# A change to a kernel

A Trainium2 kernel in Tile. Each change is traced through the code before it is run; then its result is given, and at the end why.

## The inputs

The reference program's inputs, by name, type and shape:

~~~text
x: float32 [6250, 256]
src: int32 [200000]
dst: int32 [200000]
edge_attr_128: float32 [200000, 128]
L0_gnn_W_edge: float32 [128, 256]
L0_gnn_b_edge: float32 [256]
L0_gnn_W1: float32 [256, 256]
L0_gnn_b1: float32 [256]
L0_gnn_W2: float32 [256, 256]
L0_gnn_b2: float32 [256]
L0_gnn_eps: float32 []
L0_gnn_gamma: float32 [256]
L0_gnn_beta: float32 [256]
L1_gnn_W: float32 [4, 256, 64]
L1_gnn_att: float32 [4, 128]
~~~

## The kernel

This version passes the check below. Parts that the changes do not touch are left out, as marked.

~~~python
from contextlib import ExitStack
import concourse.bass as bass
import concourse.tile as tile
from concourse import mybir
F32 = mybir.dt.float32
F32R = mybir.dt.float32r
BF16 = mybir.dt.bfloat16
I32 = mybir.dt.int32
AF = mybir.ActivationFunctionType
OP = mybir.AluOpType
AX = mybir.AxisListType
ET = mybir.EngineType
ds = bass.ds
PSUM = bass.MemoryType.PSUM
DRAM = bass.MemoryType.DRAM
P = 128
S = 14
D = 256
H = 4
F = 64
ZW = H * (F + 1)
# ... lines 22 to 26 left out
SLOPE = 0.01
NEG = -1000.0
BIG = 1e30
# ... lines 30 to 40 stand in the diff
    return bass.AP(tensor=ap.tensor, offset=ap.offset + offset, ap=dims)
def group_starts(nsub):
    return list(range(0, nsub, S)) + [nsub]
def gnn(ctx, tc, io, N, E):
    nc = tc.nc
    NSUB = -(-E // P)
    gs = group_starts(NSUB)
    G = len(gs) - 1
    KT = max(1, sum(t >= NSUB - 24 for t in gs[1:-1]))
    GU = NSUB // S
    GB = min(XB_FROM, G)
    NB = -(-N // P)
    NW = (NB + 1) * P
    SP_ = S * P
    def groups(g):
        return range(gs[g], gs[g + 1])
    def rows(t):
        return min(P, E - t * P)
    const = ctx.enter_context(tc.tile_pool(name="const", bufs=1))
    dram = ctx.enter_context(tc.tile_pool(name="dram", bufs=1, space=DRAM))
# ... lines 61 to 65 left out
    dl_tab = dram.tile([NSUB, P], BF16, name="dl_tab")
    nc.scalar.preload_act_table_set("natural_log_exp_and_others")
    src_sb = const.tile([P, NSUB], I32, name="src_sb")
    n0 = gs[1]
# ... lines 70 to 77 stand in the diff
    nc.scalar.dma_start(gf_i, io["gfl"].partition_broadcast(P))
    consts = const.tile([P, 2 * P + 1], F32, name="consts")
    nc.scalar.dma_start(consts, io["consts"])
# ... lines 81 to 96 stand in the diff
    nc.vector.memset(ones3, 1.0)
    gf = const.tile([P, 2 * G], F32, name="gf")
    nc.vector.tensor_copy(gf, gf_i)
    first, last = gf[:, :G], gf[:, G:]
    dloc = const.tile([P, NSUB], F32, name="dloc")
    pen_f = const.tile([P, NSUB + 1], F32, name="pen_f")
    RG = 10
    parts = [(0, 1)] + [(a, min(a + RG, GU)) for a in range(1, GU, RG)]
    parts = [(gs[a], gs[b], first[:, a:b]) for a, b in parts if b <= GU]
    parts += [(gs[g], gs[g + 1], first[:, g:g + 1]) for g in range(GU, G)]
    vio = const.tile([P, 2 * len(parts) + 8], F32, name="vio")
    nc.vector.memset(vio, 0.0)
    def minus_first(out, dst_i, firsts):
        k = firsts.shape[1]
        w = dst_i.shape[1]
        nc.vector.tensor_tensor(out.rearrange("p (g s) -> p g s", g=k), dst_i.rearrange("p (g s) -> p g s", g=k),
                                firsts.unsqueeze(2).to_broadcast([P, k, w // k]), op=OP.subtract)
    def positions(r, pool):
        c0, c1, firsts = parts[r]
        dst_i = pool.tile([P, RG * S], I32, tag="dst_i", name="dst_i")[:, :c1 - c0]
        nc.sync.dma_start(dst_i, io["dst_p"][:, c0:c1])
        yield
        yield
        minus_first(dloc[:, c0:c1], dst_i, firsts)
    def order(r, pool):
        c0, c1, _ = parts[r]
# ... lines 123 to 187 left out
    def tables(psum, wk):
        nc.vector.memset(negs, -BIG)
        nc.vector.tensor_scalar(gout, gf_i[:1, :G], float(N - P), None, op0=OP.min)
        nc.vector.tensor_copy(oidx, fpart[:, G - KT:])
        v0 = 2 * len(parts)
        dg = wk.tile([P, G], F32, tag="hw", name="dg")
        if G > 1:
            nc.vector.tensor_sub(dg[:, :G - 1], first[:, 1:], first[:, :G - 1])
            nc.vector.tensor_scalar(dg[:, :G - 1], dg[:, :G - 1], float(P), None, op0=OP.is_gt)
            nc.vector.tensor_reduce(vio[:, v0:v0 + 1], dg[:, :G - 1], axis=AX.X, op=OP.max)
        if G > KT:
            nc.vector.tensor_scalar(vio[:, v0 + 1:v0 + 2], first[:, G - KT - 1:G - KT], float(N - P), None,
                                    op0=OP.is_gt)
        nc.vector.tensor_scalar(vio[:, v0 + 2:v0 + 3], first[:, G - 1:], float(N - P), None, op0=OP.is_lt)
        nc.vector.tensor_scalar(dg[:, :G], nbs, float(P), None, op0=OP.is_gt)
        nc.vector.tensor_reduce(vio[:, v0 + 3:v0 + 4], dg[:, :G], axis=AX.X, op=OP.max)
        vsum = wk.tile([P, 1], F32, tag="vsum", name="vsum")
        nc.vector.tensor_reduce(vsum, vio, axis=AX.X, op=OP.add)
        nc.sync.dma_start(wc[:, :, :D], io["W_h"].rearrange("(k p) f -> p k f", p=P))
        att = wk.tile([P, 2, D], F32, tag="tt", name="att", bufs=1)
        nc.sync.dma_start(att, io["att"].partition_broadcast(P).rearrange("p (a f) -> p a f", a=2))
        yield
        yield
        ws = wk.tile([P, D], F32, tag="ag", name="ws")
        for k in range(2):
            for a in range(2):
                nc.vector.tensor_mul(ws, wc[:, k, :D], att[:, a, :])
                nc.vector.tensor_reduce(wc[:, k, D + a * H:D + (a + 1) * H],
                                        ws.rearrange("p (h f) -> p h f", h=H), axis=AX.X, op=OP.add)
        yield
        ones_m = wk.tile([P, P], F32, tag="mk", name="ones_m")
        nc.vector.memset(ones_m, 1.0 / D)
        nc.vector.memset(wc[:, :, WX - 1:], 1.0 / D)
        pm = psum.tile([P, WX - 1], F32, tag="pt", name="pm")
        for k in range(2):
            nc.tensor.matmul(pm, ones_m, wc[:, k, :WX - 1], start=(k == 0), stop=(k == 1))
        yield
        for k in range(2):
            nc.vector.tensor_sub(wc[:, k, :WX - 1], wc[:, k, :WX - 1], pm)
        pv = psum.tile([1, 1], F32, tag="pt", name="pv")
        nc.tensor.matmul(pv, vsum, ones_m[:, :1], start=True, stop=True)
        yield
        tf = wk.tile([1, 1], F32, tag="vsum", name="tf")
        nc.vector.tensor_scalar(tf, pv, 0.0, None, op0=OP.is_gt)
        nc.vector.tensor_copy(trips, tf)
    def break_columns():
        h = NSUB // 2
        for c0, c1 in ((1, h), (h, NSUB)):
            nc.vector.tensor_tensor(pen_f[:, c0:c1], dloc[:, c0:c1], dloc[:, c0 - 1:c1 - 1], op=OP.not_equal)
            nc.vector.tensor_scalar(pen_f[:, c0:c1], pen_f[:, c0:c1], -BIG, None, op0=OP.mult)
            yield
        nc.vector.memset(pen_f[:, :GU * S].rearrange("p (g s) -> p g s", s=S)[:, :, 0], -BIG)
        for g in range(GU, G):
            nc.vector.memset(pen_f[:, gs[g]:gs[g] + 1], -BIG)
        nc.vector.memset(pen_f[:, NSUB:], -BIG)
    def break_rows(psum, wk):
        gi = wk.tile([P, 2], I32, tag="gi", name="gi", bufs=1)
        nc.vector.memset(gi, -(1 << 20))
        nc.sync.dma_start(gi[:G, :1], io["gfl"][:G].unsqueeze(1))
        if G > 1:
            nc.sync.dma_start(gi[1:G, 1:], io["gfl"][G:2 * G - 1].unsqueeze(1))
        fl = wk.tile([P, 2, G], F32, tag="fl", name="fl", bufs=1)
        whole = dloc[:, :GU * S].rearrange("p (g s) -> p g s", s=S)
        for c, e in ((0, 0), (1, S - 1)):
            nc.vector.tensor_copy(fl[:, c, :GU], whole[:, :, e])
            for g in range(GU, G):
                t = gs[g] if c == 0 else gs[g + 1] - 1
                nc.vector.tensor_copy(fl[:, c, g:g + 1], dloc[:, t:t + 1])
        pr = psum.tile([P, 2, P], F32, tag="pt", name="pr")
        for c in range(2):
            nc.tensor.transpose(pr[:G, c, :], fl[:, c, :], ident)
        yield
        gf2 = wk.tile([P, 2], F32, tag="gf2", name="gf2", bufs=1)
        nc.vector.tensor_copy(gf2, gi)
        fx = wk.tile([P, P + 1], F32, tag="fx", name="fx", bufs=1)
        lx = wk.tile([P, P + 1], F32, tag="lx", name="lx", bufs=1)
        nc.vector.memset(fx[:G, P:], BIG)
        nc.vector.tensor_copy(fx[:G, :P], pr[:G, 0])
        nc.vector.tensor_sub(lx[:G, :1], gf2[:G, 1:], gf2[:G, :1])
        nc.vector.tensor_copy(lx[:G, 1:], pr[:G, 1])
        yield
        pen = wk.tile([P, 3, P + 1], F32, tag="pen", name="pen", bufs=1)
        nc.vector.memset(pen[:G], 0.0)
        nc.vector.tensor_tensor(pen[:G, 0], fx[:G], lx[:G], op=OP.not_equal)
        nc.vector.tensor_tensor(pen[:G, 1, :P], lx[:G, 1:], lx[:G, :P], op=OP.not_equal)
        nc.vector.tensor_tensor(pen[:G, 2, :P], fx[:G, 1:], fx[:G, :P], op=OP.not_equal)
        nc.vector.tensor_scalar(pen[:G], pen[:G], -BIG, None, op0=OP.mult)
        nc.sync.dma_start(pen_tab, pen[:G].rearrange("g a p -> g (a p)"))
    def place_rows(t0, psum, wk):
        w = min(P, NSUB - t0)
# ... lines 278 to 283 stand in the diff
    def rsqrt_steps(out, var, tmp):
        nc.scalar.activation(out, var, AF.Ln, bias=eps_c)
        nc.scalar.activation(out, out, AF.Exp, scale=-0.5)
        yield
        nc.vector.tensor_mul(tmp, out, out)
        yield
        nc.vector.scalar_tensor_tensor(tmp, var, LN_EPS, tmp, op0=OP.add, op1=OP.mult)
        yield
        nc.vector.tensor_scalar(tmp, tmp, -0.5, 1.5, op0=OP.mult, op1=OP.add)
        yield
        nc.vector.tensor_mul(out, out, tmp)
    def weave(*steps):
        todo = list(steps)
        while todo:
            todo = [s_ for s_ in todo if next(s_, True) is None]
    def rsqrt(*args):
        weave(rsqrt_steps(*args))
    def split3(out, v, pool):
        r = pool.tile(list(v.shape), F32, tag="split", name="split_r")
# ... lines 303 to 312 left out
        for _ in finish_steps(o, ag, h, rstd, pool):
            pass
    def finish_steps(o, ag, h, rstd, pool):
# ... lines 316 to 318 left out
        nc.vector.scalar_tensor_tensor(rd, rd, 0.0, rd, op0=OP.is_le, op1=OP.add)
        nc.vector.reciprocal(rd, rd)
        t = pool.tile([P, D], F32, tag="fin", name="fin")
        nc.vector.tensor_tensor(t.rearrange("p (h f) -> p h f", f=F), ag[:, :, :F],
                                rd.unsqueeze(2).to_broadcast([P, H, F]), op=OP.mult)
        yield
        nc.vector.scalar_tensor_tensor(t, h, rstd, t, op0=OP.mult, op1=OP.add)
# ... lines 326 to 331 left out
        next(steps)
        yield
        weave(steps)
        nc.vector.scalar_tensor_tensor(rs[:, 1:], mv[:, :1], -1.0, rs[:, :1], op0=OP.mult, op1=OP.mult)
        nc.scalar.activation(o, t, AF.Identity, bias=rs[:, 1:], scale=rs[:, :1])
# ... lines 337 to 343 stand in the diff
    cs = list(zip(cuts, cuts[1:]))
    stat = stage.enter_context(tc.tile_pool(name="stat", bufs=1))
    def mlp(hw, h2_dst, pool, pps, parts_=(None,)):
        w = len(parts_) * P
        p1 = pps.tile([P, 2, w], F32, tag="pt", name="p1")
        r1 = pool.tile([P, 2, w], F32, tag="r1", name="r1", bufs=1)
        for m in range(2):
# ... lines 351 to 369 stand in the diff
            if part is not None:
                part(p2[:, :, cols_])
    def part_stats(g, pool):
        def part(p2):
            mk = pool.tile([P, P], F32, tag="mk", name="mk")
            nc.vector.tensor_scalar(mk, iota_r, nbs[:, g:g + 1], None, op0=OP.is_lt)
# ... lines 376 to 380 left out
            for m in range(2):
                nc.vector.scalar_tensor_tensor(pm[:, m], mk, g_mean[:, m, g:g + 1], pm[:, m],
                                               op0=OP.mult, op1=OP.subtract)
                nc.scalar.activation(pm[:, m], pm[:, m], AF.Square, accum_out=g_sq[:, m, g:g + 1])
        return part
    def edge_messages(early, width, src_cols, ea, pool, gp, pe):
        xg = gp.tile([P, 2, D], F32, tag="xg", name="xg")
# ... lines 388 to 402 left out
    def merge(m, v, s_, m_, q_, n_, total, d):
# ... lines 404 to 406 left out
        nc.vector.tensor_tensor(d, m_, m.unsqueeze(2).to_broadcast([P, 2, w]), op=OP.subtract)
        nc.vector.tensor_mul(d, d, d)
        nc.vector.tensor_tensor(d, d, n_.unsqueeze(1).to_broadcast([P, 2, w]), op=OP.mult)
        nc.vector.tensor_add(d, d, q_)
        nc.vector.tensor_reduce(v, d, axis=AX.X, op=OP.add)
    def stats_early(pool, wk):
# ... lines 413 to 415 left out
        yield
        if SG > 0:
            rn = pool.tile([P, 1], F32, name="st_rn")
            nc.vector.tensor_reduce(en[:, :1], nbs[:, :SG], axis=AX.X, op=OP.add)
# ... lines 420 to 425 left out
    def stats_of_groups(mv, mp):
        mean, var = mv[:, :, 0], mv[:, :, 1]
        for o, i in ((ST["es"], g_sum), (ST["em"], g_mean), (ST["eq"], g_sq)):
            nc.vector.tensor_copy(o[:, :, SE - G + SG:], i[:, :, SG:])
        merge(mean, var, ST["es"], ST["em"], ST["eq"], ST["en"], 1.0 / N, ST["dif"])
        nc.vector.tensor_scalar(var, var, 1.0 / N, 0.0, op0=OP.mult, op1=OP.max)
# ... lines 432 to 460 stand in the diff
                nc.vector.tensor_add(hw[:, :, 0], hw[:, :, 0], old)
            if g + 1 < G:
                end = nc.values_load(span_i[:1, g:g + 1], engines=[ET.DVE], min_val=0, max_val=P - 1,
                                     skip_runtime_bounds_check_because="the value is clamped")
                new = wk.tile([P, 2], F32, tag="carry", name="carry")
                nc.vector.tensor_scalar(new, pT[:, :, ds(end, 1)].rearrange("p k o -> p (k o)"), keep0[:, g:g + 1],
                                        None, op0=OP.mult)
# ... lines 468 to 474 stand in the diff
            if g < two and g % 2 == 0:
                HW[g + 1] = wk.tile([P, 2, 2 * P], F32, tag="hw", name="hw")
                yield from totals(g, acc, xw, HW[g + 1][:, :, :P])
                return
            hw = HW.pop(g, None)
            if hw is None:
                hw = wk.tile([P, 2, P], F32, tag="hw", name="hw1")
                yield from totals(g, acc, xw, hw)
                both = [g]
# ... lines 484 to 492 stand in the diff
            xw = wk.tile([P, D], F32, tag="xw", name="xw", bufs=3)
            nc.sync.dma_start(xw, io["x"][ds(base, P)])
            return xw
        def first_table():
            b_bc = be_bc.unsqueeze(1).to_broadcast([P, TB, D])
            whole = N // (TB * P) * TB * P
            todo = [(r0, r0 + TB * P, P, TB) for r0 in range(0, whole, TB * P)]
            for r0 in range(whole, N, P):
                todo.append((r0, min(r0 + P, N), min(P, N - r0), 1))
            loaded = []
            wide = pen_f.shape[1] >= TB * D
            for i in range(len(todo) + LEAD):
                if i < len(todo):
                    a0, a1, n, b = todo[i]
                    if wide and i % (LEAD + 1) == 0:
                        xr = pen_f[:, :TB * D].rearrange("p (b d) -> p b d", b=TB)
                    else:
                        xr = gp.tile([P, TB, D], F32, tag="xr", name="xr", bufs=LEAD + (not wide))
                    xr = xr[:n, :b]
                    nc.sync.dma_start(xr, io["x"][a0:a1].rearrange("(p b) d -> p b d", p=n))
                    loaded.append(xr)
                if i >= LEAD:
                    a0, a1, n, b = todo[i - LEAD]
                    xr = loaded.pop(0)
# ... lines 517 to 526 stand in the diff
            for t in range(t0, t1):
# ... lines 528 to 554 stand in the diff
        PT, XG, HL = {}, {}, {}
        def fetch(k):
            g, j0, w = pairs_[k]
            XG[k] = gp.tile([P, 2, D], F32, tag="xg", name="xg")
            for i in range(w):
                t = gs[g] + j0 + i
                nc.gpsimd.indirect_dma_start(
                    out=XG[k][:, i, :], out_offset=None, in_=io["x"] if g < GB else xb_tab,
                    in_offset=bass.IndirectOffsetOnAxis(ap=src_sb[:, t:t + 1], axis=0))
        def features(k):
            g, j0, w = pairs_[k]
            pt = PT[k] = pe.tile([P, 2, D], F32, tag="pe", name="pt")
            if g < GB:
                nc.tensor.matmul(pt[:, :w], ones3, bias3[:, :w], start=True, stop=False)
            for i in range(w):
                nc.tensor.matmul(pt[:, i, :], EA.pop(gs[g] + j0 + i), we_sb, start=not g < GB, stop=(not g < GB or i == w - 1))
        def sums(k):
            g, j0, w = pairs_[k]
            nc.vector.tensor_add(PT[k][:, :w], PT[k][:, :w], XG.pop(k)[:, :w])
        def upper(k):
            g, j0, w = pairs_[k]
            HL[k] = hlp.tile([P, 2, 2, D], F32R, tag="hl", name="hl")
            nc.scalar.activation(HL[k][:, :w, 0], PT[k][:, :w], AF.Relu)
        def lower(k):
            g, j0, w = pairs_[k]
            nc.vector.scalar_tensor_tensor(HL[k][:, :w, 1], PT.pop(k)[:, :w], 0.0, HL[k][:, :w, 0].bitcast(F32),
                                           op0=OP.max, op1=OP.subtract)
        def add_up(k):
            g, j0, w = pairs_[k]
            n = gs[g + 1] - gs[g]
            if j0 == 0:
                ACC[g] = pg.tile([P, 2, D], F32, tag="acc", name="acc")
            hl = HL.pop(k)
            for i in range(w):
                nc.tensor.matmul(ACC[g].rearrange("p a d -> p (a d)"), OH[g][:, j0 + i],
                                 hl[:, i].rearrange("p a d -> p (a d)"), start=(j0 + i == 0), stop=(j0 + i == n - 1))
        K = len(pairs_)
        firsts_ = [k for k in range(K) if pairs_[k][1] == 0]
        lasts_ = [k for k in range(K) if k + 1 == K or pairs_[k + 1][1] == 0]
        TG = max(0, min(G - 3, GB + len(parts) + 2))
        with tc.manual_schedule(engines={ET.DVE, ET.PE, ET.Activation, ET.SP}):
            def run(gen):
                for _ in gen:
# ... lines 598 to 629 stand in the diff
                    if g == GB - 1:
# ... lines 631 to 639 stand in the diff
                    if 1 <= k:
# ... lines 641 to 669 stand in the diff
                    step(rest)
                if g >= GB:
                    step(checks)
                if k < K and g == TG and pairs_[k][1] == 0:
                    while step(side):
# ... lines 675 to 694 stand in the diff
        nc.sync.dma_start(io["h2T"].rearrange("(k p) n -> p k n", p=P), h2T)
    def middle(h2T, stats, ahead=()):
        with ExitStack() as st:
            mp = st.enter_context(tc.tile_pool(name="mp", bufs=1))
            BB = CH // P
            yp = st.enter_context(tc.tile_pool(name="yp", bufs=2))
            zp = st.enter_context(tc.tile_pool(name="zp", bufs=1))
            sm = st.enter_context(tc.tile_pool(name="sm", bufs=3))
            pz = st.enter_context(tc.tile_pool(name="pz", bufs=4, space=PSUM))
# ... lines 704 to 715 left out
            late = [ci for ci, (c0, c1) in enumerate(cs) if not any(a0 <= c0 and c1 <= a1 for a0, a1, _ in ahead)]
# ... lines 717 to 725 left out
            def relus(ci, k):
# ... lines 727 to 729 left out
                nc.scalar.activation(M["hn", ci][:, k, :c1 - c0], h2T[:, k, c0:c1], AF.Relu,
                                     bias=sh[:, k:k + 1], scale=sc[:, k:k + 1])
# ... lines 732 to 749 left out
            def products(ci):
# ... lines 751 to 753 left out
                for b in range((c1 - c0) // P):
                    if b % 2 == 0:
                        qs.append(pz.tile([P, 2, 4 * P], F32, tag="pz", name="q"))
# ... lines 757 to 762 left out
            def tables_out(ci):
# ... lines 764 to 781 left out
                for q, j, n in two:
# ... lines 783 to 786 left out
                    for b in range(n):
                        nc.scalar.activation(zt[:, j + b, :ZW].rearrange("p (h f) -> p h f", f=F + 1)[:, :, :F],
                                             q[:, b, :D].rearrange("p (h f) -> p h f", f=F), AF.Copy,
                                             scale=rr[:, j + b:j + b + 1])
                for z0, z1 in ((c0, min(c1, N // P * P)), (max(c0, N // P * P), min(c1, N))):
                    if z1 > z0:
                        b0, n = (z0 - c0) // P, min(P, z1 - z0)
# ... lines 794 to 805 left out
            with tc.manual_schedule(engines={ET.DVE, ET.PE, ET.Activation, ET.SP}):
# ... lines 807 to 819 left out
                for i in range(nch + 3):
# ... lines 821 to 830 left out
                    next(d, None)
# ... lines 832 to 834 left out
                    if i in late and todo:
                        load(todo.pop(0))
# ... lines 837 to 840 left out
    stage.close()
    with ExitStack() as st:
        one = st.enter_context(tc.tile_pool(name="one2", bufs=1))
        ring = one.tile([P, RING * S, ZR], F32, name="ring")
        ohp = st.enter_context(tc.tile_pool(name="ohp2", bufs=2))
# ... lines 846 to 856 stand in the diff
        for i in range(3):
            d_ = one.tile([H, P + 1], F32, name=f"down{i}")
# ... lines 859 to 861 left out
            downs.append(d_)
            ups.append(u_)
        T = {"slot": 0}
        def size(g):
            return gs[g + 1] - gs[g]
# ... lines 867 to 870 left out
        def gather(g):
            n = size(g)
            slot = T["slot"] if T["slot"] + n <= RING * S else 0
            T["slot"] = slot + n
# ... lines 875 to 879 left out
            T["zg", g] = zg
        def loads(g):
# ... lines 882 to 884 left out
            dlb = ohp.tile([P, SP_], BF16, tag="dlb", name="dlb")
            nc.sync.dma_start(dlb[:, :n * P], dram_view(dl_tab, gs[g] * P, [[0, P], [1, n * P]]))
            edw = wk.tile([P, EW], F32, tag="edw", name="edw", bufs=9)
            nc.sync.dma_start(edw, ed_tab[ds(base, P)])
            T["dlb", g], T["edw", g] = dlb, edw
        def load_pen(g):
# ... lines 891 to 893 left out
            T["pen", g] = pen
        def load_h(g):
            base = nc.values_load(gf_i[:1, g:g + 1], engines=[ET.SP], min_val=0, max_val=N - 1,
                                  skip_runtime_bounds_check_because=IN_RANGE)
            hw = wk.tile([P, 2, P], F32, tag="hw", name="hw2")
            nc.sync.dma_start(hw, hT_tab.rearrange("(k p) n -> p k n", p=P)[:, :, ds(base, P)])
# ... lines 900 to 910 stand in the diff
            nc.scalar.copy(by_head(brk, g), pen_f[:, gs[g]:gs[g + 1]].unsqueeze(1).to_broadcast([P, H, n]))
            nc.scalar.copy(brk[:, H * n:H * n + 1], negs)
# ... lines 913 to 919 stand in the diff
                    yield
                nc.tensor.matmul(pd[:, j].rearrange("p h c -> p (h c)"), ohT[:, j * P:(j + 1) * P],
# ... lines 922 to 934 stand in the diff
            nc.vector.tensor_tensor_scan(out[:, :n], T["brk", g][:, :n], v[:, :n], -BIG, op0=OP.add, op1=OP.max)
        def scan_back(out, v, g):
            n = H * size(g)
            nc.vector.tensor_tensor_scan(out[:, :n][:, ::-1], T["brk", g][:, 1:n + 1][:, ::-1], v[:, :n][:, ::-1],
                                         -BIG, op0=OP.add, op1=OP.max)
        def logits(g):
            n = H * size(g)
            e = wk.tile([P, S * H], F32, tag="e", name="e")
            v = wk.tile([P, S * H], F32, tag="v", name="v")
            nc.vector.tensor_reduce(by_edge(e, g), T.pop(("pd", g))[:, :size(g)], axis=AX.X, op=OP.add)
            nc.vector.tensor_add(by_edge(e, g), by_edge(e, g), T["zg", g][:, :, ZW:])
            nc.vector.scalar_tensor_tensor(e[:, :n], e[:, :n], SLOPE, e[:, :n], op0=OP.mult, op1=OP.max)
            nc.vector.tensor_scalar(v[:, :n], e[:, :n], 0.0, NEG, op0=OP.is_equal, op1=OP.mult)
            nc.vector.tensor_add(v[:, :n], v[:, :n], e[:, :n])
            run = wk.tile([P, S * H], F32, tag="run", name="run")
# ... lines 950 to 956 stand in the diff
        def rows_between(g):
            pen, tr = T.pop(("pen", g)), T.pop(("tr", g))
            down, up = downs[g % 3], ups[g % 3]
            nc.vector.tensor_tensor_scan(down[:, 1:], pen[:, 1, :P], tr[:, 0], down[:, :1], op0=OP.add, op1=OP.max)
            nc.vector.tensor_tensor_scan(up[:, :P][:, ::-1], pen[:, 2, :P][:, ::-1], tr[:, 1][:, ::-1], -BIG,
                                         op0=OP.add, op1=OP.max)
            both = wk.tile([H, 2, P], F32, tag="both", name="both")
            nc.vector.tensor_add(both[:, 0], down[:, :P], pen[:, 0, :P])
# ... lines 965 to 972 stand in the diff
        def maxima(g):
            n, w = H * size(g), size(g)
            top, bk, v = T.pop(("top", g)), T.pop(("bk", g)), T.pop(("v", g))
            ends = by_head(top, g)[:, :, 0:w:w - 1]
            nc.vector.tensor_tensor(ends, ends, bk.rearrange("p c h -> p h c"), op=OP.max)
            run = wk.tile([P, S * H], F32, tag="run2", name="run2")
            scan_on(run, top, g)
# ... lines 980 to 986 stand in the diff
                dm = wk.tile([1, H], F32, tag="dm", name="dm")
                nc.vector.tensor_tensor(dm, bk[:1, 0], by_head(m, g)[:1, :, 0], op=OP.subtract)
                nc.scalar.activation(dm, dm, AF.Exp)
                T["dm", g] = dm
            T.pop(("brk", g))
        def weigh(g, j0, w):
            n = size(g)
            if j0 == 0:
                T["acc", g] = pa.tile([P, H, F + 1], F32, tag="acc", name="acc2")
            y = yp.tile([P, 2, H, F + 1], F32, tag="y", name="y")
            nc.vector.tensor_tensor(
                y[:, :w], T["zg", g][:, j0:j0 + w, :ZW].rearrange("p s (h f) -> p s h f", f=F + 1),
                by_edge(T["ex", g], g)[:, j0:j0 + w].unsqueeze(3).to_broadcast([P, w, H, F + 1]), op=OP.mult)
            for i in range(w):
                nc.tensor.matmul(T["acc", g].rearrange("p h f -> p (h f)"), T["oh", g][:, j0 + i, :],
                                 y[:, i].rearrange("p h f -> p (h f)"), start=(j0 + i == 0), stop=(j0 + i == n - 1))
        def carry(g):
            acc = T["acc", g]
            if g > 0:
                pcs = wk.tile([1, ZW], F32, tag="pcs", name="pcs")
                nc.scalar.copy(pcs, T.pop(("pc", g - 1)))
# ... lines 1008 to 1021 left out
            yield from finish_steps(o, T.pop(("acc", g)), px, T.pop(("edw", g))[:, EW - 1:], wk)
# ... lines 1023 to 1038 left out
        def run(gen):
            for _ in gen:
                pass
        def step(queue):
            while queue:
                if next(queue[0], True) is None:
                    return
                queue.pop(0)
        with tc.manual_schedule(engines={ET.DVE, ET.PE, ET.Activation, ET.SP}):
# ... lines 1048 to 1057 left out
            for i in range(G + 2):
                work = summed(i)
                units = [(g, *u) for g in work for u in pairs(g)]
                hots = [onehots(g) for g in summed(i + 1)]
                outs = [leave(g) for g in summed(i - 1) if ("acc", g) in T]
# ... lines 1063 to 1077 left out
                def some(k, parts=True):
                    for _ in range(min(k, len(units))):
                        weigh(*units.pop(0))
                        if parts:
                            next(parts_, None)
                if i == G - 1 and i > turn + 1:
                    for j in range(len(units)):
                        some(1)
                        if j % 2:
                            step(outs)
                        else:
                            step(hots)
                    while outs or hots:
                        step(outs)
                        step(hots)
                    logits(i)
                    out = [leave(g) for g in work]
                    step(out)
                    step(out)
                    rows_between(i)
                    step(out)
                    continue
# ... lines 1100 to 1106 stand in the diff
                for g in among([i - 1] if i <= turn else []):
                    rows_between(g)
                if i < G:
                    logits(i)
# ... lines 1111 to 1132 stand in the diff
            lo_f = one.tile([P, 1], F32, name="lo_f")
            lo_i = one.tile([P, 1], I32, name="lo_i")
            b_f = one.tile([P, 1], F32, name="b_f")
            nc.vector.memset(b_f, 0.0)
            with tc.For_i(0, NB, 1):
                nc.vector.tensor_scalar(lo_f, b_f, float(N - P), None, op0=OP.min)
                nc.vector.tensor_copy(lo_i, lo_f)
                nc.vector.tensor_scalar(b_f, b_f, float(P), None, op0=OP.add)
                base = nc.values_load(lo_i[:1], engines=[ET.SP, ET.Activation], min_val=0, max_val=N - P,
                                      skip_runtime_bounds_check_because="the value is a minimum with the bound")
                body(lo_f, base)
    def edge_columns(t, lo_f, pool):
# ... lines 1145 to 1148 left out
        dl = pool.tile([P, 1], F32, tag="s_dl", name="s_dl")
        nc.vector.tensor_copy(dl, dc_)
        nc.vector.tensor_sub(dl, dl, lo_f)
        oh = pool.tile([P, P], F32, tag="s_oh", name="s_oh")
        nc.vector.tensor_scalar(oh, iota_r, dl, None, op0=OP.is_equal)
        return sc_, oh
    def slow_first(h2T, lo_f, base):
        with ExitStack() as st:
            pool = st.enter_context(tc.tile_pool(name="sl0", bufs=1))
            pps = st.enter_context(tc.tile_pool(name="sl0p", bufs=1, space=PSUM))
            tot = pool.tile([P, D], F32, name="tot")
            nc.vector.memset(tot, 0.0)
            with tc.For_i(0, NSUB, 1) as t:
                sc_, oh = edge_columns(t, lo_f, pool)
# ... lines 1163 to 1166 left out
                acc = pps.tile([P, D], F32, name="s_acc")
# ... lines 1168 to 1171 left out
            pT = pps.tile([P, 2, P], F32, tag="pt", name="s_pT")
# ... lines 1173 to 1178 left out
    def slow_second(lo_f, base):
        with ExitStack() as st:
            pool = st.enter_context(tc.tile_pool(name="sl1", bufs=1))
            pps = st.enter_context(tc.tile_pool(name="sl1p", bufs=1, space=PSUM))
# ... lines 1183 to 1196 left out
            def logits(t):
                sc_, oh = edge_columns(t, lo_f, pool)
# ... lines 1199 to 1203 left out
                ohT = pool.tile([P, P], BF16, tag="s_ohT", name="s_ohT")
                nc.vector.tensor_scalar(ohT, dbc, fp, None, op0=OP.is_equal)
                pd = pps.tile([P, H, 3], F32, tag="s_pd", name="s_pd")
# ... lines 1207 to 1215 left out
            with tc.For_i(0, NSUB, 1) as t:
                zg, oh, ohT, v = logits(t)
# ... lines 1218 to 1232 left out
            with tc.For_i(0, NSUB, 1) as t:
                zg, oh, ohT, v = logits(t)
                pd = pps.tile([P, H, 3], F32, tag="s_pd", name="s_pdm")
# ... lines 1236 to 1245 left out
                acc = pps.tile([P, ZW], F32, name="s_acc1")
# ... lines 1247 to 1251 left out
    def stats_of_all(h2T):
        def stats(mv, mp):
            cuts = [(c, min(c + 512, N)) for c in range(0, N, 512)]
# ... lines 1255 to 1261 left out
    with tc.For_i(0, redo, 1):
        with tc.tile_pool(name="tab_s", bufs=1) as ts_:
# ... lines 1264 to 1270 left out
def kernel(**inputs):
# ... lines 1272 to 1275 left out
    x, src, dst, ea = a["x"], a["src"], a["dst"], a["edge_attr_128"]
    N, E = x.shape[0], src.shape[0]
    NSUB = -(-E // P)
    starts = group_starts(NSUB)
    EP = NSUB * P
# ... lines 1281 to 1291 left out
    eap = np.zeros((EP, P), ea.dtype)
# ... lines 1293 to 1318 left out
    io = {k[3:]: nc.dram_tensor(k, v.shape, mybir.dt.from_np(v.dtype), kind="ExternalInput").ap()
          for k, v in arrays.items()}
    io["out"] = nc.dram_tensor("out", (N, D), F32, kind="ExternalOutput").ap()
    for k, s in kernel.debug.items():
        io[k] = nc.dram_tensor("out_" + k, s, F32, kind="ExternalOutput").ap()
# ... lines 1324 to 1328 left out
~~~

## The check

Each version is built for the chip and then run in the instruction-level simulator with its race detector on. The run must end, and the outputs must be finite and agree with the reference within bounds. A version can fail by a data race, a semaphore race, a deadlock, NaN or inf, wrong values, a read of memory that it has not written, or a refusal by the build. The simulator fills memory that was never written with NaN and refuses most reads of bytes that still belong to an earlier tile. Tile gives a tile its slot at its first write; tiles of one tag take their slots in the order in which the code first writes them, while other ready work may be reordered; a deadlock over slots is found when the kernel is built.

## Change 1, to the kernel above

~~~diff
--- before.py
+++ after.py
@@ -30,11 +30,12 @@
 XB_FROM = 8
 TB = 4
 LEAD = 2
+LOOK = 3
 RING = 5
 YB = 8
-SHORT = 9
+SHORT = 7
 XTB = 4
-FIRST = 256
+FIRST = 384
 CH = 512
 IN_RANGE = "the value is an id of a node, which the kinds of inputs bound"
 def dram_view(ap, offset, dims):
@@ -70,8 +71,6 @@
     nc.sync.dma_start(src_sb[:, :n0], io["src_p"][:, :n0])
     we_sb = const.tile([P, D], F32, name="we_sb")
     nc.scalar.dma_start(we_sb, io["W_edge"])
-    be_row = const.tile([1, D], F32, name="be_row")
-    nc.scalar.dma_start(be_row, io["b_edge"])
     be_bc = const.tile([P, D], F32, name="be_bc")
     nc.scalar.dma_start(be_bc, io["b_edge"].rearrange("o d -> (o d)").partition_broadcast(P))
     gf_i = const.tile([P, 2 * G], I32, name="gf_i")
@@ -81,16 +80,17 @@
     ident = consts[:, :P]
     iota_r = consts[:, P:2 * P]
     iota_c = consts[:, 2 * P:2 * P + 1]
-    be3 = const.tile([1, 3, D], BF16, name="be3")
-    br = const.tile([1, D], F32, name="br")
-    nc.vector.tensor_copy(be3[:, 0], be_row)
-    nc.vector.tensor_sub(br, be_row, be3[:, 0])
-    nc.vector.tensor_copy(be3[:, 1], br)
-    nc.vector.tensor_sub(be3[:, 2], br, be3[:, 1])
     bias3 = const.tile([3, 2, D], BF16, name="bias3")
-    for c in range(3):
-        for i in range(2):
-            nc.scalar.dma_start(bias3[c:c + 1, i], be3[:, c])
+    def bias_rows(row):
+        be3 = row[:1, :3 * D // 2].bitcast(BF16).rearrange("p (c d) -> p c d", c=3)
+        br = row[:1, 2 * D:3 * D]
+        nc.vector.tensor_copy(be3[:, 0], be_bc[:1])
+        nc.vector.tensor_sub(br, be_bc[:1], be3[:, 0])
+        nc.vector.tensor_copy(be3[:, 1], br)
+        nc.vector.tensor_sub(be3[:, 2], br, be3[:, 1])
+        for c in range(3):
+            for i in range(2):
+                nc.scalar.dma_start(bias3[c:c + 1, i], be3[:, c])
     nil = const.tile([P, 1, 1], F32, name="nil")
     nc.vector.memset(nil, 0.0)
     ones3 = const.tile([3, P], BF16, name="ones3")
@@ -278,6 +278,7 @@
         pr = psum.tile([P, P], F32, tag="pt", name="pr2")
         nc.tensor.transpose(pr[:w], dloc[:, t0:t0 + w], ident)
         yield
+        yield
         pb = wk.tile([P, P], BF16, tag="pb", name="pb")
         nc.scalar.copy(pb[:w], pr[:w])
         nc.sync.dma_start(dl_tab[t0:t0 + w], pb[:w])
@@ -337,7 +338,7 @@
     stage = ExitStack()
     tab = stage.enter_context(tc.tile_pool(name="tab", bufs=1))
     h2T = tab.tile([P, 2, NW], F32, name="h2T")
-    eap = stage.enter_context(tc.tile_pool(name="eap", bufs=2))
+    eap = stage.enter_context(tc.tile_pool(name="eap", bufs=3))
     cuts = [0] + [min(c0, NB * P) for c0 in range(FIRST, NB * P + CH, CH)]
     if cuts[-1] - cuts[-2] > P:
         cuts.insert(-1, cuts[-1] - P)
@@ -351,19 +352,18 @@
             for k in range(2):
                 nc.tensor.matmul(p1[:, m, :], w1_sb[:, k, m * P:(m + 1) * P], hw[:, k, :w],
                                  start=(k == 0), stop=(k == 1))
-            yield
+            yield 1 if m == 0 else 4
         for m in range(2):
             nc.scalar.activation(r1[:, m, :], p1[:, m, :], AF.Relu, bias=b1_c[:, m:m + 1])
-        yield
         p2 = pps.tile([P, 2, w], F32, tag="pt", name="p2")
         for m in range(2):
             for k in range(2):
                 nc.tensor.matmul(p2[:, m, :], w2_sb[:, k, m * P:(m + 1) * P], r1[:, k, :],
                                  start=(k == 0), stop=(k == 1))
-            yield
+            yield 1 if m == 0 else 4
         for i, part in enumerate(parts_):
             if i:
-                yield
+                yield 1
             cols_ = slice(i * P, (i + 1) * P)
             for m in range(2):
                 nc.scalar.activation(h2_dst(m, i), p2[:, m, cols_], AF.Identity, bias=b2_c[:, m:m + 1])
@@ -432,29 +432,23 @@
         nc.vector.tensor_add(mean, mean, b2_c)
     AHEAD = []
     with ExitStack() as st:
-        gp = st.enter_context(tc.tile_pool(name="gp", bufs=14))
+        gp = st.enter_context(tc.tile_pool(name="gp", bufs=11))
         ldp = st.enter_context(tc.tile_pool(name="ldp", bufs=1))
         wk = st.enter_context(tc.tile_pool(name="wk", bufs=2))
-        hlp = st.enter_context(tc.tile_pool(name="hlp", bufs=4))
-        ohp = st.enter_context(tc.tile_pool(name="ohp", bufs=2))
-        pi = st.enter_context(tc.tile_pool(name="pi", bufs=1, space=PSUM))
-        pe = st.enter_context(tc.tile_pool(name="pe", bufs=4, space=PSUM))
+        hlp = st.enter_context(tc.tile_pool(name="hlp", bufs=6))
+        ohp = st.enter_context(tc.tile_pool(name="ohp", bufs=3))
+        pe = st.enter_context(tc.tile_pool(name="pe", bufs=5, space=PSUM))
         pg = st.enter_context(tc.tile_pool(name="pg", bufs=2, space=PSUM))
         pps = st.enter_context(tc.tile_pool(name="pps", bufs=1, space=PSUM))
-        carried, turned = [None], set()
-        row0 = pi.tile([P, 3 * P], F32, name="row0")
-        iota_p = row0[:, :P]
-        nc.vector.tensor_copy(iota_p, iota_r)
+        carried = [None]
         def totals(g, acc, xw, hw):
             ag = wk.tile([P, D], F32, tag="ag", name="ag")
             nc.vector.scalar_tensor_tensor(ag, xw, opem[:, g:g + 1], acc[:, 1], op0=OP.mult, op1=OP.add)
             nc.vector.tensor_add(ag, ag, acc[:, 0])
-            yield
-            pT = row0[:, P:].rearrange("p (k n) -> p k n", k=2)
+            pT = acc[:, 0].rearrange("p (k n) -> p k n", k=2)
             for k in range(2):
                 nc.tensor.transpose(pT[:, k, :], ag[:, k * P:(k + 1) * P], ident)
-            yield
-            turned.add(g)
+            yield 3
             nc.scalar.copy(hw, pT)
             old = carried[0]
             if old is not None:
@@ -468,7 +462,6 @@
                 if old is not None:
                     nc.vector.scalar_tensor_tensor(new, old, whole0[:, g:g + 1], new, op0=OP.mult, op1=OP.add)
                 carried[0] = new
-            yield
         HW = {}
         def flush(g, acc, xw):
             two = G - G % 2 - 2
@@ -484,9 +477,12 @@
             else:
                 yield from totals(g, acc, xw, hw[:, :, P:])
                 both = [g - 1, g]
+            yield -1
             bases = [nc.values_load(gf_i[:1, q:q + 1], engines=[ET.Activation], min_val=0, max_val=N - 1,
                                     skip_runtime_bounds_check_because=IN_RANGE) for q in both]
             yield from mlp(hw, lambda m, i: h2T[:, m, ds(bases[i], P)], wk, pps, [part_stats(q, wk) for q in both])
+            if len(both) > 1:
+                room[0] = 3
         def window(g):
             base = nc.values_load(gf_i[:1, g:g + 1], engines=[ET.SP], min_val=0,
                                   max_val=N - 1, skip_runtime_bounds_check_because=IN_RANGE)
@@ -517,10 +513,10 @@
                     nc.vector.tensor_tensor(xr, xr, b_bc[:n, :b], op=OP.add)
                     nc.sync.dma_start(xb_tab[a0:a1].rearrange("(p b) d -> p b d", p=n), xr)
                 yield
-        def pieces(m):
-            t0, t1 = gs[2 * m], gs[min(2 * m + 2, G)]
-            ea_t = eap.tile([P, 2 * SP_], F32, tag="ea", name="ea_t")
-            cuts = [0, 2, 8, t1 - t0] if m == 0 else [0, t1 - t0]
+        def pieces(g):
+            t0, t1 = gs[g], gs[g + 1]
+            ea_t = eap.tile([P, SP_], F32, tag="ea", name="ea_t")
+            cuts = [0, 2, 8, t1 - t0] if g == 0 else [0, t1 - t0]
             for c0, c1 in zip(cuts, cuts[1:]):
                 if c1 > c0:
                     nc.sync.dma_start(ea_t[:, c0 * P:c1 * P], io["eaT"][:, (t0 + c0) * P:(t0 + c1) * P])
@@ -528,27 +524,32 @@
                 EA[t] = ea_t[:, (t - t0) * P:(t - t0 + 1) * P]
         def ahead():
             c0 = AHEAD[-1][1] if AHEAD else 0
-            c1 = max([c for c in cuts if c0 <= c <= c0 + SP_], default=c0)
+            c1 = max([c for c in cuts if c0 <= c <= c0 + SP_ // 2], default=c0)
             if c1 > c0:
-                xa = eap.tile([P, 2 * SP_], F32, tag="ea", name="ea_x")
+                xa = eap.tile([P, SP_], F32, tag="ea", name="ea_x")
                 xa = xa[:, :2 * (c1 - c0)].rearrange("p (k n) -> p k n", k=2)
                 nc.sync.dma_start(xa, io["xT"].rearrange("(k p) n -> p k n", p=P)[:, :, c0:c1])
                 AHEAD.append((c0, c1, xa))
         def hot(g):
             n = gs[g + 1] - gs[g]
-            OH[g] = ohp.tile([P, S, P], F32R, tag="oh", name="oh")
+            oh = OH[g] = ohp.tile([P, S, P], F32R, tag="oh", name="oh")
+            if g == 0:
+                nc.vector.tensor_tensor(oh[:, :n], iota_r.unsqueeze(1).to_broadcast([P, n, P]),
+                                        dloc[:, gs[g]:gs[g] + n].unsqueeze(2).to_broadcast([P, n, P]), op=OP.is_equal)
+                return
+            for i in range(n):
+                nc.scalar.activation(oh[:, i], iota_r, AF.Square, bias=dloc[:, gs[g] + i:gs[g] + i + 1], scale=-1.0)
+                if i % 3 == 2:
+                    yield
             h = (n + 1) // 2
             for c0, c1 in ((0, h), (h, n)):
                 if c1 > c0:
-                    dl = dloc[:, gs[g] + c0:gs[g] + c1]
-                    nc.vector.tensor_tensor(OH[g][:, c0:c1], iota_p.unsqueeze(1).to_broadcast([P, c1 - c0, P]),
-                                            dl.unsqueeze(2).to_broadcast([P, c1 - c0, P]), op=OP.is_equal)
+                    nc.scalar.activation(oh[:, c0:c1], oh[:, c0:c1].bitcast(F32), AF.Relu, bias=1.0, scale=-2.0)
                 yield
         def zeros():
             for c0 in range(0, NW, 640):
                 nc.scalar.copy(h2T[:, :, c0:min(c0 + 640, NW)], nil.to_broadcast([P, 2, min(640, NW - c0)]))
-                if c0 % 1280:
-                    yield
+                yield
         pairs_ = [(g, j0, min(2, gs[g + 1] - gs[g] - j0)) for g in range(G) for j0 in range(0, gs[g + 1] - gs[g], 2)]
         EA, OH, ACC, XW = {}, {}, {}, {}
         early = stats_early(stat, wk)
@@ -598,32 +599,44 @@
                     pass
             run(positions(0, ldp))
             pieces(0)
+            bias_rows(gp.tile([P, TB * D], F32, tag="xr", name="row", bufs=LEAD))
             run(hot(0))
             load_rest()
             XW[0] = window(0)
+            if G > 1:
+                pieces(1)
             side = [positions(r, ldp) for r in range(1, len(parts))]
             rest = [first_table()]
             checks = [order(r, ldp) for r in range(len(parts))]
-            hots, flushes, final = iter(()), [], []
+            hots, active, extras, room = iter(()), [], [], [0]
             fill = zeros()
-            extras = [place_rows(t0, pps, wk) for t0 in range(0, NSUB, P)]
-            for f in (0, 1):
-                if f < K:
-                    fetch(f)
-                    features(f)
+            for f in range(min(LOOK, K)):
+                fetch(f)
+                features(f)
             def step(queue):
                 while queue:
                     if next(queue[0], True) is None:
                         return True
                     queue.pop(0)
                 return False
+            def drive(k, hurry):
+                for a in list(active):
+                    if k >= a[0] and (a[2] > 0 or active[0] is a):
+                        a[2] = next(a[1], 0)
+                        if a[2] == 0:
+                            active.remove(a)
+                        else:
+                            a[0] = k + (1 if hurry else abs(a[2]))
+                            if a[2] < 0:
+                                a[2] = -1
             for k in range(K + 2):
                 g = pairs_[min(k, K - 1)][0]
+                hurry = g >= G - 2
                 if k < K and pairs_[k][1] == 0:
                     hots = hot(g + 1) if g + 1 < G else iter(())
-                    if g % 2 == 0 and g + 2 < G:
-                        pieces(g // 2 + 1)
-                    elif g % 2 == 0:
+                    if g + 2 < G:
+                        pieces(g + 2)
+                    else:
                         ahead()
                     if g + 1 < G:
                         XW[g + 1] = window(g + 1)
@@ -631,9 +644,9 @@
                         while step(rest):
                             pass
                 j = k - firsts_[g] if k < K else 99
-                if k + 2 < K:
-                    fetch(k + 2)
-                    features(k + 2)
+                if k + LOOK < K:
+                    fetch(k + LOOK)
+                    features(k + LOOK)
                 if k < K:
                     sums(k)
                     upper(k)
@@ -641,29 +654,27 @@
                         lower(k - 1)
                 elif k == K:
                     lower(k - 1)
-                fresh = k - 2 in lasts_
                 if k >= 2:
                     add_up(k - 2)
                     if k - 2 in lasts_:
-                        run(fill)
                         gg = pairs_[k - 2][0]
-                        flushes.append(flush(gg, ACC.pop(gg), XW.pop(gg)))
-                        if gg == G - 1:
-                            final.append(flushes[-1])
-                        if gg > TG and extras:
-                            flushes.append(extras.pop(0))
+                        active.append([k + (1 if hurry else 4), flush(gg, ACC.pop(gg), XW.pop(gg)), 1])
                 if k == min(2, K - 1):
                     places_rest()
-                if j >= 3:
+                if k == (31 if G > 8 else 1):
+                    run(fill)
+                elif 2 <= k < 31 and k % 3:
+                    next(fill, None)
+                if j >= 1:
                     next(hots, None)
                 if k < K and pairs_[min(k + 1, K - 1)][0] != g:
                     run(hots)
-                if k < 7:
-                    next(fill, None)
-                if k < K and not (fresh and len(flushes) == 1):
-                    step(flushes)
-                    if len(flushes) > 1 or g >= G - 2:
-                        step(flushes)
+                drive(k, hurry)
+                if room[0]:
+                    room[0] -= 1
+                    if extras and next(extras[0], True) is not None:
+                        extras.pop(0)
+                        room[0] = 0
                 if len(side) >= len(parts) - 1 or not rest:
                     step(side)
                 if 2 <= k < K and k % 2 == 0:
@@ -675,20 +686,17 @@
                         pass
                     while step(checks):
                         pass
-                    flushes.append(tables(pps, wk))
-                    extras = [break_columns(), break_rows(pps, wk)] + extras
+                    extras = [tables(pps, wk), break_columns(), break_rows(pps, wk)]
+                    extras += [place_rows(t0, pps, wk) for t0 in range(0, NSUB, P)]
+                    room[0] = 0
                 if k == K - 1:
                     ahead()
                 if k == max(0, K - 6):
                     run(early)
-            if final and final[0] in flushes:
-                flushes.remove(final[0])
-                while G > 1 and G - 2 not in turned:
-                    step(flushes)
-                for _ in range(3):
-                    next(final[0], None)
-                flushes.append(final[0])
-            for q in (side, rest, checks, flushes, extras):
+            while active:
+                k += 1
+                drive(k, True)
+            for q in (side, rest, checks, extras):
                 while step(q):
                     pass
     if "h2T" in io:
@@ -846,11 +854,10 @@
         wk = st.enter_context(tc.tile_pool(name="wk2", bufs=3))
         yp = st.enter_context(tc.tile_pool(name="yp2", bufs=YB))
         ps = st.enter_context(tc.tile_pool(name="ps2", bufs=1, space=PSUM))
-        pa = st.enter_context(tc.tile_pool(name="pa2", bufs=3, space=PSUM))
-        cst = ps.tile([P, P + 2 * S * H + 4 * H], F32, name="cst")
-        pds = ps.tile([P, 3, S, H, 3], F32, name="pds")
-        iota_p = cst[:, :P]
-        nc.vector.tensor_copy(iota_p, iota_r)
+        pa = st.enter_context(tc.tile_pool(name="pa2", bufs=2, space=PSUM))
+        exs = ps.tile([P, 2, S * H], F32, name="exs")
+        pds = [ps.tile([P, S, H, 3], F32, name=f"pds{i}") for i in range(2)]
+        trbk = ps.tile([P, 2 * P + 4 * H], F32, name="trbk")
         niota = one.tile([P, 1], F32, name="niota")
         nc.vector.tensor_scalar(niota, iota_c, -1.0, None, op0=OP.mult)
         downs, ups = [], []
@@ -900,11 +907,11 @@
             T["hw", g] = hw
         def places(g):
             n = size(g)
-            ohT = ohp.tile([P, SP_], BF16, tag="ohT", name="ohT")
+            ohT = ohp.tile([P, SP_], BF16, tag="ohT", name="ohT", bufs=3)
             nc.scalar.activation(ohT[:, :n * P], T.pop(("dlb", g))[:, :n * P], AF.Square, bias=niota)
             T["ohT", g] = ohT
             yield
-            nc.scalar.activation(ohT[:, :n * P], ohT[:, :n * P], AF.Relu, bias=1.0, scale=-1.0)
+            nc.scalar.activation(ohT[:, :n * P], ohT[:, :n * P], AF.Relu, bias=1.0, scale=-2.0)
         def breaks(g):
             n = size(g)
             brk = wk.tile([P, S * H + 1], F32, tag="brk", name="brk", bufs=5)
@@ -913,7 +920,7 @@
             T["brk", g] = brk
         def dst_parts(g):
             n = size(g)
-            pd = T["pd", g] = pds[:, g % 3]
+            pd = T["pd", g] = pds[g % 2]
             ohT = T.pop(("ohT", g))
             for j in range(n):
                 if j and j % 2 == 0:
@@ -922,13 +929,15 @@
                                  T["edw", g].bitcast(BF16)[:, :3 * H], start=True, stop=True)
         def onehots(g):
             n = size(g)
-            T["oh", g] = ohp.tile([P, S, P], F32, tag="oh", name="oh", bufs=3)
+            oh = T["oh", g] = ohp.tile([P, S, P], F32, tag="oh", name="oh", bufs=3)
+            for i in range(n):
+                nc.scalar.activation(oh[:, i], iota_r, AF.Square, bias=dloc[:, gs[g] + i:gs[g] + i + 1], scale=-1.0)
+                if i % 4 == 3:
+                    yield
             h = (n + 1) // 2
             for c0, c1 in ((0, h), (h, n)):
                 if c1 > c0:
-                    nc.vector.tensor_tensor(
-                        T["oh", g][:, c0:c1], iota_p.unsqueeze(1).to_broadcast([P, c1 - c0, P]),
-                        dloc[:, gs[g] + c0:gs[g] + c1].unsqueeze(2).to_broadcast([P, c1 - c0, P]), op=OP.is_equal)
+                    nc.scalar.activation(oh[:, c0:c1], oh[:, c0:c1], AF.Relu, bias=1.0, scale=-2.0)
                 yield
         def scan_on(out, v, g):
             n = H * size(g)
@@ -950,7 +959,7 @@
             scan_on(run, v, g)
             top = wk.tile([P, S * H], F32, tag="top", name="top")
             scan_back(top, run, g)
-            tr = ps.tile([H, 2, P], F32, tag="tr", name="tr")
+            tr = trbk[:H, :2 * P].rearrange("h (c p) -> h c p", c=2)
             nc.tensor.transpose(tr[:, 0], by_head(top, g)[:, :, size(g) - 1], ident)
             nc.tensor.transpose(tr[:, 1], by_head(top, g)[:, :, 0], ident)
             T["v", g], T["top", g], T["tr", g] = v, top, tr
@@ -965,8 +974,8 @@
             nc.vector.tensor_add(both[:, 1], up[:, 1:], pen[:, 0, 1:])
             if g + 1 < G:
                 nc.scalar.copy(downs[(g + 1) % 3][:, :1], down[:, P:])
-            b0 = P + 2 * S * H + g % 2 * 2 * H
-            bk = cst[:, b0:b0 + 2 * H].rearrange("p (c h) -> p c h", c=2)
+            b0 = 2 * P + g % 2 * 2 * H
+            bk = trbk[:, b0:b0 + 2 * H].rearrange("p (c h) -> p c h", c=2)
             for c in range(2):
                 nc.tensor.transpose(bk[:, c], both[:, c], ident[:H, :H])
             T["bk", g] = bk
@@ -980,7 +989,7 @@
             m = wk.tile([P, S * H], F32, tag="m", name="m")
             scan_back(m, run, g)
             nc.vector.tensor_sub(v[:, :n], v[:, :n], m[:, :n])
-            ex = cst[:, P + (g % 2) * S * H:P + (g % 2 + 1) * S * H]
+            ex = exs[:, g % 2]
             nc.scalar.activation(ex[:, :n], v[:, :n], AF.Exp)
             T["ex", g] = ex
             if g > 0:
@@ -1100,7 +1109,6 @@
                 while out:
                     step(out)
                 step(outs)
-                step(hots)
                 some(1, False)
                 step(spots)
                 step(spots)
@@ -1111,22 +1119,24 @@
                 some(1)
                 step(hots)
                 some(1)
+                step(hots)
                 some(1)
                 step(outs)
+                step(hots)
                 for g in among([i] if i >= turn else []):
                     rows_between(g)
                 some(1)
+                step(hots)
                 step(outs)
                 some(1)
-                step(outs)
                 step(hots)
                 while outs:
                     step(outs)
-                some(len(units))
+                while units or hots:
+                    some(1)
+                    step(hots)
                 for _ in parts_:
                     pass
-                while hots:
-                    step(hots)
     def blocks(body):
         with ExitStack() as st:
             one = st.enter_context(tc.tile_pool(name="slow", bufs=1))
~~~

### Trace

1. The hunks, in order.
- Constants: `LOOK = 3`, `SHORT` 9 to 7, `FIRST` 256 to 384.
- `be_row`, `be3` and `br` leave `const`. `bias_rows(row)` builds the three bf16 parts in a borrowed `xr` tile of `gp`.
- `place_rows`: one more `yield` between the transpose and its copy.
- `eap` goes from 2 buffers of 2*SP_ to 3 of SP_.
- `mlp`: yields carry delays.
- First stage: `gp` 14 to 11, `hlp` 4 to 6, `ohp` 2 to 3, `pi` removed, `pe` 4 to 5. `pT` moves into `acc[:, 0]`.
- `flush`: `yield -1`, and `room[0] = 3` after a pair.
- `pieces(g)` handles one group; `ahead` takes at most 896 columns.
- `hot`: group 0 on VectorE, later groups as Square and Relu on ScalarE.
- `zeros` yields every time.
- Main loop: lookahead 3, `drive`, hots from `j >= 1`, extras by `room`.
- Second stage: `cst`, three `pds` slices and `tr` become `exs`, two `pds` tiles and `trbk`; `pa` 3 to 2; `onehots` on ScalarE; new step order.

2. `bias_rows`. `row` is [P, 1024] F32. `row[:1, :384]` viewed as BF16 gives 768 elements, so "(c d)" with c=3 and d=256 fits. `br` is F32 columns 512 to 767, disjoint from the first 384. `be_bc[:1]` is filled by the retained ScalarE-queue DMA. The writers of `bias3` precede `features(0)` in the code. The data closes. The tag `xr` is requested with `bufs=LEAD`, and `first_table` requests `LEAD + (not wide)`. These agree when NSUB+1 >= 1024.

3. PSUM of the first stage. Before: pi 1 + pe 4 + pg 2 + pps 1 = 8 banks. After: pe 5 + pg 2 + pps 1 = 8. Each `pt` or `acc` is 2*256*4 = 2048 bytes, one bank. With lookahead 3, pairs k to k+3 keep four `pt` tiles live, below 5. This closes.

4. `pT = acc[:, 0]...`. Is the sum destroyed before it is read? `ag` takes `acc[:, 1]`, then `nc.vector.tensor_add(ag, ag, acc[:, 0])`, and the transposes read `ag`. The true dependency through `ag` puts the overwrite after both reads. All matmuls of that accumulation have ended, so clearing the bank's bits harms nothing. Slots: the flush of g starts at L+6, resumes at L+9 (L is the last pair of g), and `ACC[g+2]` is first written at L+10. Closed.

5. `eap`. Before the loop `pieces(0)` and `pieces(1)` run; k=0 adds `pieces(2)`, so three tiles. At k=7 `pieces(3)` wants group 0's slot, whose last `features` (pair 6) was issued at k=3. At the end `ahead` takes the freed slots one by one, and 2*896 = 1792 = SP_ columns fit. Bytes: 3*7168 = 21504 against 2*14336 = 28672.

6. Other space: `hlp` +8192, `ohp` +7168, `gp` xg -6144, `eap` -7168, removed const tiles -3584 (1024 + 1536 + 1024). The printed terms net -1536 in the first stage. Second stage: one more `ohT` is +3584, met by the same -3584.

7. `hot(g)`, arithmetic. Square(-iota + dloc) is 0 on a match and at least 1 otherwise. Relu(1 - 2q) is 1 or 0. The tile is F32R and is read as F32 by bitcast. ScalarE takes a [128,1] bias pointer, as the Trainium skill's ScalarE page allows. The formula is right wherever `dloc` holds data.

8. `hot(g)`, who writes `dloc` before the read? The writer is `minus_first(dloc[:, c0:c1], dst_i, firsts)` in `positions`. `parts` starts with `(0, 1)`, so `run(positions(0, ldp))` fills only columns 0 to 13 when GU >= 1. Groups 1 to 10 (columns 14 onwards) belong to `positions(1)`, which sits in `side`.
Trips of `side`, with `len(side) >= len(parts) - 1` true at the start:
- k=0: `step(side)` issues the DMA into `dst_i` and stops at the first `yield`.
- k=1: it stops at the second `yield`.
- k=2: `minus_first` writes columns 14 onwards.

9. Trips of `hots`. At k=0, `pairs_[0][1] == 0` gives `hots = hot(1)`, and j=0, so no step. At k=1, j = 1 - 0 = 1 and `if j >= 1: next(hots, None)` runs. `hot(1)` skips the g == 0 branch and emits Square for i = 0, 1, 2 with `bias=dloc[:, gs[g] + i:gs[g] + i + 1]`, which is columns 14, 15 and 16. It pauses at `if i % 3 == 2`. The write of those columns is emitted at k=2. Within k=2 itself, `next(hots)` again comes before `step(side)`, so columns 17 to 19 are read early too.

10. Could scheduling put the write first? The reads are traced before the write, so the dependence recorded between them is write-after-read: `minus_first` must wait for the Squares. ScalarE follows its order in `manual_schedule`. No schedule supplies the data first. The old gate `j >= 3` gave a first step at k=3, one trip after the write at k=2, which fits the writer's timing exactly.

11. Could another line fill columns 14 to 19? `load_rest`, called before the loop, has its body left out. The printed writer of `dloc` is `positions`, and part 1 is still queued in `side` for these same columns. On the printed lines those bytes are unwritten at k=1. The finding: six columns of a `const` tile are read before their only printed write.

12. `pps`, one buffer. `place_rows` holds `pr` over three calls. Let L be the last pair of G-3, with G even. That flush finishes at L+10 and sets room, so extras, if any are left by then, run at L+10, L+11 and L+12. Flush G-2 starts at L+10 and first writes `p1` at L+12, before the third extras call. Does that lock? The `p1` matmul waits for `nc.scalar.copy(pb[:w], pr[:w])`. That copy needs only the finished transpose, and no ScalarE use of `p1` is emitted between. PE stalls and then proceeds; no cycle is visible. The other helpers: `tables` spends calls 1 to 3 without PSUM and 4 to 6 with `pm` and `pv`; `break_rows` takes three calls.

13. Second-stage PSUM. `exs` 448 bytes, two `pds` of 672, `trbk` 272*4 = 1088, one bank each, plus `pa` 2 gives 6 for these tiles alone. Before: `cst`, `pds`, `tr` and `pa` 3 is 6 too for the tiles that these replace. `tr` uses columns 0 to 255 and `bk` 256 to 271; both are transposes, so nothing accumulates across them.

14. `places` and `onehots` in the second stage. Scale -2 still gives 1 at 0 and 0 from 1 upward. `dloc` is complete by then. The `while units or hots` tail drains both lists.

15. Weighing. Steps 8 to 11 give a fault certain on every schedule wherever G > 3 (so that `TG` is above 0), met in the first pairs of the run. The `xr` buffer count and the `pps` overlap are only possible. The forecast is a run that builds and then reads `dloc` columns 14 to 16 before anything has written them. If the simulator reports only the consequence, it would show as NaN in the one-hot of group 1.

Verdict before the run: it reads memory that it has not written, or goes out of bounds (chance of passing: 8 in 100).

### Result

The version read memory that it had not written, or went out of bounds.

~~~text
RuntimeError: Attempt to read data for sbuf tensor dloc_84 (id: 15) accessed memory that's uninitialized
~~~

## Trying a fix

Steps 8 to 11 found this fault. The message names `dloc_84` as unwritten SBUF, which is the `dloc` whose columns 14 to 16 `hot(1)` reads at k=1, before `positions(1)` writes them at k=2. The id 15 is the tensor's, not a column. The line at fault is `if j >= 1:`.

~~~diff
--- before.py
+++ after.py
@@ -666,5 +666,5 @@
                 elif 2 <= k < 31 and k % 3:
                     next(fill, None)
-                if j >= 1:
+                if j >= 3:
                     next(hots, None)
                 if k < K and pairs_[min(k + 1, K - 1)][0] != g:
~~~

The first Square of `hot(1)` now comes at k=3, after `minus_first` at k=2. A full group still gives four calls, and `run(hots)` emits the rest at its last pair, three trips before `add_up` needs them. No tile or byte is added. Later parts regain the old margin of two trips. The main risk is a hidden second fault, such as two `pds` tiles where three slices stood, since the left-out loop lines decide their order. Chance of passing: 76 in 100.

The patched version passed the check.

The pass bears out that the early start of `hot(1)` was the fault; the patched version was not run on a chip. The patch cures it, but also holds back the later groups, giving up the start at `j >= 1`. Finishing `positions(1)` before the loop is another place, not run. "regain the old margin of two trips" is false as a margin: they start two trips later. The `pds` risk was a guess at left-out lines.

## Why change 1 failed

The rule comes from the check's description: a version can fail by a read of memory that it has not written. A dependency tracker that meets a read before its write can only hold the write back.

Before the change, `if j >= 3:` let `hot(1)` start one trip after `minus_first` had been emitted.

A chip would be harmed: by the code, columns 14 to 19 would feed the one-hot with whatever SBUF held (not run).

The trace in hindsight. The forecast was right. Steps 8 and 9 decided it; the message confirms the tile, though not the columns.

Step 3 is false: "pairs k to k+3 keep four `pt` tiles live, below 5". In trip k, `features(k + LOOK)` comes before `lower(k - 1)`, so pairs k-1 to k+3 are live: five tiles, exactly the five buffers.

Step 11 left the omitted body of `load_rest` open; the message, taken with the run that passed, settles that nothing filled those bytes early enough. The doubts of step 15 about the `xr` buffer count and the `pps` overlap name code that the patched version keeps, and it passed in the simulator.

To carry over. When a generator-driven consumer is started earlier, count the trips of the generator that fills its operand, including its bare `yield` lines and the order of the two steps within a trip. Check the first group separately, since its producer may still be warming up there.
